# A change to a kernel

A Trainium2 kernel in Tile. Each change is traced through the code before it is run; then its result is given, and at the end why.

## The inputs

The reference program's inputs, by name, type and shape:

~~~text
x: float32 [4, 192, 128, 128]
L0_conv_w_qkv: float32 [768, 192, 1, 1]
L0_conv_w_dw: float32 [768, 1, 3, 3]
L0_conv_w_proj: float32 [192, 192, 1, 1]
L0_conv_w_fc1: float32 [12, 192, 1, 1]
L0_conv_b_fc1: float32 [12]
L0_conv_w_fc2: float32 [192, 12, 1, 1]
L0_conv_b_fc2: float32 [192]
L0_conv_temperature: float32 [8, 1, 1]
L1_conv_pos_w: float32 [192, 1, 3, 3]
L1_conv_pos_b: float32 [192]
L1_conv_qkv_w: float32 [576, 192]
L1_conv_proj_w: float32 [192, 192]
~~~

## The kernel

This version passes the check below. Parts that the changes do not touch are left out, as marked.

~~~python
from contextlib import ExitStack
import concourse.bass as bass
import concourse.tile as tile
from concourse import mybir
from concourse._compat import with_exitstack
F32 = mybir.dt.float32
BF16 = mybir.dt.bfloat16
AF = mybir.ActivationFunctionType
ALU = mybir.AluOpType
AX = mybir.AxisListType
B, C, H, W = 4, 192, 128, 128
HEADS0 = 8
CH0 = C // HEADS0
RED = 12
NPX = H * W
HALF = 96
G = 64
NG = 3
RB = 4
NB = H // RB
PX = RB * W
RING = 12
RING_V = 16
SPARE = 3
NT = 9
HD1 = 32
# ... lines 27 to 32 stand in the diff
    def __init__(self, change, change_rank):
        self.ops, self.pools = [], {}
        self.change, self.change_rank = change, change_rank
    def add(self, engine, rank, cost, run, after=(), shape=None, latency=LATENCY):
        op = dict(engine=engine, rank=rank, cost=cost, run=run, shape=shape, latency=latency, seq=len(self.ops))
        op.update(after=list(after), first=[], users=[], issued=[])
        self.ops.append(op)
        return op
    def hold(self, pool, bufs, first, last):
        self.pools.setdefault((pool, bufs), []).append((first, last))
    def order(self):
        import heapq
        for (_, bufs), held in self.pools.items():
            held.sort(key=lambda h: (h[0]["rank"], h[0]["seq"]))
            for i, (first, _) in enumerate(held):
                if i >= bufs:
                    first["after"] += held[i - bufs][1]
                if i and held[i - 1][0] is not first:
                    first["first"].append(held[i - 1][0])
        for op in self.ops:
            op["left"] = len(op["after"]) + len(op["first"])
            for o in op["after"]:
                o["users"].append(op)
            for o in op["first"]:
                o["issued"].append(op)
# ... lines 58 to 68 left out
        while events:
            now = events[0][0]
            while events and events[0][0] <= now:
                seq = heapq.heappop(events)[1]
                if seq >= 0:
                    ready[self.ops[seq]["engine"]].append(self.ops[seq])
            for engine, ops in ready.items():
                if not ops or free[engine] > now:
                    continue
# ... lines 78 to 84 left out
                out.append(op)
# ... lines 86 to 92 left out
def runs(n, dy, size, reflect):
    p, i = divmod(n, NB)
    out = []
    for o in range(RB):
        r = i * RB + o + dy
        if not 0 <= r < H:
            if not reflect:
                continue
            r = -r if r < 0 else 2 * (H - 1) - r
        at = (p * H + r) % size
# ... lines 103 to 109 left out
def reached(n, dy):
    p, i = divmod(n, NB)
    rows = [i * RB + o + dy for o in range(RB)]
    return {p * NB + (-r if r < 0 else 2 * (H - 1) - r if r >= H else r) // RB for r in rows if -4 < r < H + 3}
class Stage:
    def __init__(self, ctx, tc, prefix, sbuf, psum, pools={}, change=(0.13, 0.05)):
        self.nc, self.bufs = tc.nc, {**sbuf, **psum}
# ... lines 117 to 125 left out
    def tile(self, tag, key, shape=(128, PX), dtype=F32):
        t = self.tiles[key] = self.pools[tag].tile(list(shape), dtype, tag=tag, name="_".join(map(str, key)))
        return t
# ... lines 129 to 140 left out
        after = self.written[kind, m, n] + self.readers.get((kind, m, n - size // RB), [])
# ... lines 142 to 150 left out
FULL, COLS, ROWS, QUADS, QUARTERS = "128x128", "128x64", "64x128", "128x32", "64x64"
HALVES = [slice(0, G), slice(G, 128)]
EXTRA = 2 * B * CH0 + B
SM = EXTRA + B * 2 * CH0
XV = 8
GATE = "wl wl2 dwl fc1T bfc1 fc2T bfc2 eye wprojT".split()
SECOND = "wp1 wq1 wq2 wkv wkv2 wo wo2 posw posb pick order spread".split()
# ... lines 158 to 209 left out
PLACES = {
# ... lines 211 to 263 left out
    "store1": (9.7231, 0),
}
@with_exitstack
def channel_attention_then_dilated_attention(ctx: ExitStack, tc: tile.TileContext, d, out: bass.AP):
    nc = tc.nc
    x = d["x"]
    const = ctx.enter_context(tc.tile_pool(name="const", bufs=1))
    dram = ctx.enter_context(tc.tile_pool(name="dram", bufs=1, space=bass.MemoryType.DRAM))
    def load(pool, name):
        t = pool.tile(list(d[name].shape), d[name].dtype, tag=name, name=name)
        nc.sync.dma_start(t, d[name])
        return t
    mix1, mix2, biases = [], [], []
    for b in range(B):
        mix1.append(const.tile([128, C], F32, tag=f"mix1{b}", name=f"mix1{b}"))
# ... lines 279 to 290 stand in the diff
        for p in range(B // 2):
            xsum = gate_p.tile([128, 3, NB], F32, tag="xsum", name=f"xsum{p}")
            xcol = gate_p.tile([128, 3, 2, H], F32, tag="xcol", name=f"xcol{p}")
            xrow = gate_p.tile([128, 3, 3], F32, tag="xrow", name=f"xrow{p}")
            nc.gpsimd.memset(xrow, 0.0)
            sums.append((xsum, xcol, xrow))
        later = {}
        def load_later(name, pool):
            later[name] = load(pool, name)
        def load_mix(b):
            nc.sync.dma_start(mix2[b][0:G], d["wp2"])
        loads = [(load_later, n, gate_w) for n in GATE] + [(load_later, n, wts2) for n in SECOND]
        loads += [(load_mix, b) for b in range(B)]
        project(tc, x, load, loads, sums, qk_dram, v_dram, v2_dram)
        gates = [
            lambda ps, p=p: gate_bias(nc, gate_p, ps, p, *sums[p], *(later[n] for n in GATE), biases[p])
            for p in range(B // 2)
        ]
        channel_attention(tc, d, load, qk_dram, mix1, mix2, band_p, u_p, gates)
        w2 = {n: later[n] for n in SECOND}
    second_pass(tc, x, w2, xv_p, mix1, mix2, biases, v_dram, v2_dram, out)
def project(tc, x, load, other_loads, sums, qk_dram, v_dram, v2_dram):
    nc = tc.nc
    with ExitStack() as ctx:
        wts = ctx.enter_context(tc.tile_pool(name="p1w", bufs=1))
        wx, wx2, dwv = (load(wts, n) for n in ("wx", "wx2", "dwv"))
        stage = Stage(ctx, tc, "p1", dict(xt=4, xs=2, us=6, v=3, v2=3, side=3, ring=1), dict(pu=6, pa=1), change=(0.2, 3.9276))
# ... lines 318 to 320 left out
        ring.append(rings.tile([128, RING + SPARE, W + 2], F32, tag="ring2", name="ring2"))
        for r in ring:
            nc.gpsimd.memset(r[:, :, 0 : W + 2 : W + 1], 0.0)
        plan_projection(nc, stage, x, wx, wx2, dwv, vboth, ring, sums, qk_dram, v_dram, v2_dram)
        for i, run in enumerate(other_loads):
            stage.schedule.add("SP", 8 + i, 0.5, run)
        stage.run(tc)
def plan_projection(nc, stage, x, wx, wx2, dwv, vboth, ring, sums, qk_dram, v_dram, v2_dram):
# ... lines 329 to 331 left out
    def place(n):
        p, i = divmod(n, NB)
        return 2 * p, slice(i * RB, (i + 1) * RB)
    def loads(n):
        im0, rows = place(n)
        t = tile_of("xt", ("xt", n), (128, 3, PX))
        nc.sync.dma_start(t[:, 0:2, :], x[im0 : im0 + 2, 0:128, rows, :].rearrange("b c h w -> c b (h w)"))
        for im in range(2):
            nc.sync.dma_start(t[HALVES[im], 2, :], flat(x[im0 + im, 128:C, rows, :]))
        if n % 2:
            other = tile_of("xs", ("xs", n))
            for im in range(2):
                nc.sync.dma_start(other[HALVES[1 - im]], flat(x[im0 + im, 128:C, rows, :]))
    def first_half(n, mt):
        for im in range(2):
            pu = tile_of("pu", ("pu", n, mt, im))
            mm(pu, wx[:, mt * 128 : (mt + 1) * 128], tiles["xt", n][:, im, :], start=True, stop=False)
    def second_half(n, mt):
        for im in range(2):
            w = wx2[HALVES[im], mt * 128 : (mt + 1) * 128]
            mm(tiles["pu", n, mt, im], w, tiles["xt", n][HALVES[im], 2, :], start=False, stop=True)
    def shared_pair(n):
        for e in range(2):
            to = tile_of("pu", ("pu", n + e, 3, 2))
            of = tiles["xs", n + 1] if e else tiles["xt", n][:, 2, :]
            for im in range(2):
                half = HALVES[(im + e) % 2]
                mm(to[HALVES[im]], wx2[half, 2 * C + 128 :], of[half], start=True, stop=False)
    def shared_tile(n):
        for im in range(2):
            to = tiles["pu", n, 3, 2][HALVES[im]]
            mm(to, wx[:, 2 * C + 128 :], tiles["xt", n][:, im, :], start=False, stop=True)
    def qk_evict(n, mt, im):
        us = tiles.get(("us", n, mt)) or tile_of("us", ("us", n, mt), (128, RB, 2, W))
        nc.scalar.copy(us[:, :, im, :], rows3(tiles.pop(("pu", n, mt, im))))
# ... lines 367 to 373 stand in the diff
        at = n * RB % RING
        nc.scalar.copy(ring[m][:, at : at + RB, 1 : W + 1], rows3(tiles.pop(("pu", n, 3, m))))
    by_row = lambda a: a.rearrange("p r b w -> p (r b) w")
    def centre(n, shared):
        at = n * RB % RING
        if shared:
            to, of = rows3(tile_of("v2", ("v", n, True))), ring[2][:, at : at + RB, 1 : W + 1]
        else:
            to, of = tile_of("pa", ("pa", n), (128, RB, 2, W)), vboth[:, at : at + RB, :, 1 : W + 1]
            to, of = by_row(to), by_row(of)
        nc.scalar.activation(to, of, AF.Copy, scale=dwv[:, 2 if shared else 0, 4:5])
    def tap(n, t, last):
        acc = tiles["pa", n]
        to = tile_of("v", ("v", n, False), (128, RB, 2, W)) if last else acc
        for at, length, o in runs(n, t // 3 - 1, RING, False):
            nc.vector.scalar_tensor_tensor(
                by_row(to[:, o : o + length]),
# ... lines 391 to 396 left out
    def side(n, t):
        to = tile_of("side", ("side", n, t))
        for at, length, o in runs(n, t // 3 - 1, RING, False):
            nc.scalar.activation(
                rows3(to)[:, o : o + length, :],
# ... lines 402 to 405 left out
    def side_sum(n, t):
        v, z = rows3(tiles["v", n, True]), rows3(tiles.pop(("side", n, t)))
        reach = runs(n, t // 3 - 1, RING, False)
        rows = slice(reach[0][2], reach[-1][2] + reach[-1][1])
        nc.gpsimd.tensor_add(v[:, rows, :], v[:, rows, :], z[:, rows, :])
    def v_store(n, shared):
        im0, rows = place(n)
        t = tiles.pop(("v", n, shared))
        if not shared:
            by_channel = lambda a: a.rearrange("c h b w -> c (h b w)")
            nc.sync.dma_start(by_channel(v_dram[im0 // 2, :, rows]), by_channel(t))
            return
        for im in range(2):
            nc.sync.dma_start(flat(v2_dram[im0 + im, :, rows, :]), t[HALVES[im], :])
    def totals(n):
        p, i = divmod(n, NB)
        nc.vector.tensor_reduce(sums[p][0][:, :, i : i + 1], tiles["xt", n], AX.X, ALU.add)
    def edges(n, k):
        p, i = divmod(n, NB)
        nc.gpsimd.tensor_copy(
            sums[p][1][:, k, :, i * RB : (i + 1) * RB].rearrange("p c r -> p r c"),
            rows3(tiles["xt", n][:, k, :])[:, :, 0 : W : W - 1],
        )
    def edge_row(n, to, of):
        nc.vector.tensor_reduce(sums[n // NB][2][:, :, to : to + 1], tiles["xt", n][:, :, of : of + W], AX.X, ALU.add)
    def at(name, n, k=0):
        first, step = PLACES1.get(name) or PLACES1[f"{name}_{n % 2}"]
        return n + first + step * k
    load_ops, pairs = {}, {}
    def plan_products(n):
        if n % 2 == 0:
            for m in (n, n + 1):
                load_ops[m] = add("SP", at("loads", m), 0.5, (loads, m), latency=6.0)
            two = [load_ops[n], load_ops[n + 1]]
            pairs[n] = pairs[n + 1] = add("PE", at("shared_pair", n), 0.86, (shared_pair, n), two, QUARTERS)
# ... lines 441 to 444 left out
        for mt in range(4):
            kind = "_v" if mt == 3 else mt
            first, second = (first_half_v, second_half_v) if mt == 3 else (first_half, second_half)
# ... lines 448 to 458 left out
        last = add("PE", at("shared1", n), 0.86, (shared_tile, n), [shared], COLS)
# ... lines 460 to 480 left out
    def plan_conv(n):
# ... lines 482 to 491 left out
        prev = first = add("ACT", at("centre1", n), 0.66, (centre, n, True))
        stage.read("u", 2, n, 0, first)
        for j, t in enumerate(AROUND):
# ... lines 495 to 499 left out
        hold("v2", first, store)
# ... lines 501 to 505 left out
def gate_bias(nc, st, ps_g, p, xsum, xcol, xrow, wl, wl2, dwl, fc1T, bfc1, fc2T, bfc2, wprojI, wprojT, bias):
    if p == 0:
        nc.vector.tensor_add(wprojI, wprojI, wprojT)
    small = lambda shape, name: st.tile(shape, F32, tag=name, name=f"{name}{p}")
    sums = lambda name: ps_g.tile([128, SM], F32, tag="sm", name=name)
# ... lines 511 to 515 left out
    cut = small([128, 3, 3, 2], "cut")
    nc.vector.tensor_sub(reach[:, :, :, 1], tot.unsqueeze(2).to_broadcast([128, 3, 3]), xrow)
    for e, c in enumerate((1, 0)):
        nc.vector.tensor_copy(cut[:, :, :, e], col[:, :, c : c + 1].to_broadcast([128, 3, 3]))
        nc.vector.tensor_sub(cut[:, :, 0, e], cut[:, :, 0, e], xcol[:, :, c, H - 1])
        nc.vector.tensor_sub(cut[:, :, 2, e], cut[:, :, 2, e], xcol[:, :, c, 0])
        nc.vector.tensor_sub(reach[:, :, :, 2 * e], reach[:, :, :, 1], cut[:, :, :, e])
    yield
    taps = lambda a: a.rearrange("p y x -> p (y x)")
    lt = small([HALF, 2, 2, NT], "lt")
    for im in range(2):
        half = slice(im * G, (im + 1) * G)
        pl = sums(f"pl{p}_{im}")[:HALF, : 2 * NT].rearrange("p (m t) -> p m t", m=2)
        for m in range(2):
            cols = slice(m * HALF, (m + 1) * HALF)
            nc.tensor.matmul(pl[:, m, :], wl[:, cols], taps(reach[:, im]), start=True, stop=False)
            nc.tensor.matmul(pl[:, m, :], wl2[half, cols], taps(reach[half, 2]), start=False, stop=True)
        nc.vector.tensor_mul(lt[:, :, im, :], pl, dwl)
    pool = small([HALF, 2, 2], "pool")
    nc.vector.reduce_sum(pool, lt, axis=AX.X)
    nc.vector.tensor_scalar_mul(pool, pool, 1.0 / NPX)
    yield
    pf = sums(f"pf{p}")[:RED, :2]
# ... lines 539 to 542 left out
    yield
    pf2 = sums(f"pf2{p}")[:HALF, :4].rearrange("p (m b) -> p m b", m=2)
    for m in range(2):
        nc.tensor.matmul(pf2[:, m, :], fc2T[:, m * HALF : (m + 1) * HALF], hid, start=True, stop=True)
    gate, sig = small([HALF, 2, 2], "gate"), small([HALF, 2, 2], "sig")
    nc.vector.tensor_add(gate, pf2, bfc2.unsqueeze(2).to_broadcast([HALF, 2, 2]))
    nc.scalar.activation(sig, gate, AF.Sigmoid)
    nc.vector.tensor_mul(gate, gate, sig)
    yield
    pb = sums(f"pb{p}")[:, :NG]
    for im in range(2):
        half = slice(im * G, (im + 1) * G)
        for to, cols in ((pb[:, im : im + 1], slice(0, 128)), (pb[half, 2:3], slice(128, C))):
            for s in range(2):
                nc.tensor.matmul(to, wprojI[:, s, cols], gate[:, s, im : im + 1], start=s == 0, stop=s == 1)
    nc.vector.tensor_copy(bias, pb)
def channel_attention(tc, d, load, qk_dram, mix1, mix2, band_p, u_p, gates):
    nc = tc.nc
    with ExitStack() as ctx:
        q_p = ctx.enter_context(tc.tile_pool(name="paq", bufs=1))
        k_p = ctx.enter_context(tc.tile_pool(name="pak", bufs=1))
        wts = ctx.enter_context(tc.tile_pool(name="paw", bufs=1))
        cut_p = ctx.enter_context(tc.tile_pool(name="pac", bufs=1))
        st = ctx.enter_context(tc.tile_pool(name="pas", bufs=1))
        fin = ctx.enter_context(tc.tile_pool(name="paf", bufs=1))
        ps_c = ctx.enter_context(tc.tile_pool(name="papc", bufs=6, space=bass.MemoryType.PSUM))
        ps_g = ctx.enter_context(tc.tile_pool(name="papg", bufs=1, space=bass.MemoryType.PSUM))
        ps_s = ctx.enter_context(tc.tile_pool(name="paps", bufs=1, space=bass.MemoryType.PSUM))
# ... lines 571 to 623 stand in the diff
            nc.vector.tensor_mul(flat[:, :, 1:5:3], flat[:, :, 1:5:3], flat[:, :, 1:5:3])
            nc.vector.tensor_add(sqf, flat[:, :, 1], flat[:, :, 4])
# ... lines 626 to 676 stand in the diff
                gram.rearrange("p b (c w) -> p b c w", w=4),
                same.unsqueeze(1).unsqueeze(1).to_broadcast([HALF, B, CH0, 4]),
            )
            part = st.tile([HALF, B * CH0], F32, tag="part", name=f"part{hd}")
            nc.vector.reduce_sum(part, kept.rearrange("p b c w -> p (b c) w"), axis=AX.X)
            two = 2 * CH0
# ... lines 683 to 689 stand in the diff
                pick_row = same_row[:, r : r + 1].unsqueeze(1).to_broadcast([two, B, CH0])
                nc.vector.tensor_mul(to, extra[:, :, r * CH0 : (r + 1) * CH0], pick_row)
            nc.vector.tensor_add(own, own, other)
            sm = sums[:CH0]
            nc.tensor.matmul(sm[:, : B * CH0], fold, part, start=True, stop=False)
            nc.tensor.matmul(
                sm[:, : B * CH0], fold_rows, own.rearrange("p b c -> p (b c)"), start=False, stop=True
            )
            nc.tensor.matmul(
                sm[:, B * CH0 : 2 * B * CH0], ones[:, :CH0], sk.rearrange("p b c -> p (b c)"), start=True, stop=True
            )
            for b in range(B):
                nc.tensor.matmul(
                    sm[:, 2 * B * CH0 + b : 2 * B * CH0 + b + 1], sq[:, b, :], ones[:, :1], start=True, stop=True
                )
            by_image = lambda a: a.rearrange("p (b c) -> p b c", b=B)
            nc.vector.tensor_copy(logits[:, :, hd, :], by_image(sm[:, : B * CH0]))
            nc.vector.tensor_copy(nk[:, :, hd, :], by_image(sm[:, B * CH0 : 2 * B * CH0]))
            nc.vector.tensor_copy(nq[:, :, hd], sm[:, 2 * B * CH0 : EXTRA])
        def finish(hd):
            rows, norm_q, norm_k = logits[:, :, hd, :], nq[:, :, hd], nk[:, :, hd, :]
            wide = lambda a: a.unsqueeze(2).to_broadcast([CH0, B, CH0])
            for a in (norm_q, norm_k):
                nc.scalar.activation(a, a, AF.Sqrt)
            yield
            for a in (norm_q, norm_k):
                nc.vector.tensor_scalar_max(a, a, 1e-12)
                nc.vector.reciprocal(a, a)
            nc.vector.tensor_mul(norm_q, norm_q, tempr[:, hd : hd + 1].to_broadcast([CH0, B]))
            nc.vector.tensor_mul(rows, rows, norm_k)
            nc.vector.tensor_mul(rows, rows, wide(norm_q))
            top, tot = (fin.tile([CH0, B], F32, tag=t, name=f"{t}{hd}") for t in ("top", "tot"))
            nc.vector.tensor_reduce(top, rows, AX.X, ALU.max)
            nc.vector.tensor_sub(rows, rows, wide(top))
            nc.scalar.activation(rows, rows, AF.Exp)
            yield
            nc.vector.reduce_sum(tot, rows, axis=AX.X)
# ... lines 727 to 732 stand in the diff
                pm = ps_g.tile([HALF, B, HALF], F32, tag="gram", name=f"pm{hd}_{b}")
                two = pm.rearrange("p b c -> p (b c)")[:CH0].rearrange("p (h o) -> p h o", h=2)
                for e in range(2):
                    nc.tensor.matmul(two[:, e, :], logits[:, b + e, hd, :], wph[:, hd, :], start=True, stop=True)
                nc.vector.tensor_copy(mixed[:, b : b + 2, :], two)
            for b in range(B):
                if low:
                    nc.sync.dma_start(mix1[b][hd * CH0 : hd * CH0 + low], mixed[:low, b, :])
                if low < CH0:
                    at = G + hd * CH0 + low - 128
                    nc.sync.dma_start(mix2[b][at : at + CH0 - low], mixed[low:, b, :])
        pending = [gate(ps_s) for gate in gates]
        def step():
            while pending:
                try:
# ... lines 748 to 764 stand in the diff
        pool = lambda name, bufs, **kw: ctx.enter_context(tc.tile_pool(name=name, bufs=bufs, **kw))
        stage = Stage(
            ctx,
            tc,
            "p2",
            dict(
                xv=XV, y=3, y2=3, prod=4, middle=2, side=1, moved=1, term=4, acc=4, o=3, s_sb=1, e=2, mx=2, sm=2, e_sb=2,
            ),
            dict(pc=2, ex=2, q=1, pa=1, sc=1),
            dict(xv=xv_p),
            (0.12, 1.6704),
        )
        add, hold, tile_of, tiles = stage.schedule.add, stage.hold, stage.tile, stage.tiles
        fill, read, repeat, written = stage.fill, stage.read, stage.repeat, stage.written
        rings = pool("p2r", 1)
        wp1, wq1, wq2, wkv, wkv2, wo, wo2, posw, posb, pick, order, spread = (w2[n] for n in SECOND)
        nc.vector.tensor_scalar_add(posw[:, :, 4], posw[:, :, 4], 1.0)
        def ring_of(name, rows, width):
            return rings.tile([128, rows + SPARE, width], F32, tag=name, name=name)
# ... lines 784 to 789 left out
        def at(name, n, k=0):
            first, step = PLACES[name]
            return n + first + step * k
        mm = nc.tensor.matmul
        def loads(n, j, im):
            p, i = divmod(n, NB)
            rows = slice(i * RB, (i + 1) * RB)
            flat = lambda a: a.rearrange("c h w -> c (h w)")
            t = tile_of("xv", ("xv", n, j, im))
            if j < 2:
                of = v_dram[p, :, rows, im, :] if j else x[2 * p + im, 0:128, rows, :]
                nc.sync.dma_start(rows3(t), of)
                return
            for e, of in enumerate((x[2 * p + im, 128:C], v2_dram[2 * p + im])):
                nc.sync.dma_start(t[HALVES[e]], flat(of[:, rows, :]))
        def h_product(n, m, j):
            p = n // NB
            ps = tile_of("pc", ("ph", n, m)) if j == 0 else tiles["ph", n, m]
            for im in range(2):
                if m < 2 and m != im:
                    continue
                w = (wp1, mix1[2 * p + im], mix2[2 * p + im])[j]
                to, cols = (ps, slice(0, 128)) if m < 2 else (ps[HALVES[im]], slice(128, C))
                mm(to, w[:, cols], tiles["xv", n, j, im], start=j == 0, stop=j == 2)
        def h_evict(n, m):
            at = n * RB % RING
            nc.scalar.activation(
                hring[m][:, at : at + RB, 1 : W + 1],
                rows3(tiles.pop(("ph", n, m))),
# ... lines 819 to 821 left out
        def plan_h(n):
            loaded = [
# ... lines 824 to 826 left out
            used = [[[], []] for _ in range(3)]
            for m in range(3):
                us, shape = (0.86, FULL) if m < 2 else (0.96, COLS)
                ops = [add("PE", at(f"h_product{m}", n, j), us, (h_product, n, m, j), shape=shape) for j in range(3)]
                for j, op in enumerate(ops):
                    op["after"] += ops[j - 1 : j] if j else []
                    for im in range(2):
                        if m in (im, 2):
                            op["after"].append(loaded[j][im])
# ... lines 836 to 844 left out
        def centre(n):
            at = n * RB % RING
            to, of = tile_of("pa", ("pa", n), (128, RB, 2, W)), hboth[:, at : at + RB, :, 1 : W + 1]
# ... lines 848 to 850 left out
        def tap(n, t, last):
            acc = tiles["pa", n]
            to = tile_of("y", ("y", n), (128, RB, 2, W)) if last else acc
# ... lines 854 to 865 left out
        def moved(n, k, t):
            to = tile_of("moved", ("moved", n), (128, 2, RB, 2, W)) if k == 0 else tiles["moved", n]
# ... lines 868 to 874 left out
        def moved_sum(n, k):
            reach = runs(n, MOVED[1 - k] // 3 - 1, RING, False)
            flat = lambda a: a[:, reach[0][2] : reach[-1][2] + reach[-1][1]].rearrange("p r b w -> p (r b w)")
            of = tiles["moved", n]
            nc.gpsimd.dma_start(flat(tiles["y", n] if k else of[:, 0]), flat(of[:, 1 - k]), accum_op=ALU.add)
        def side(n, ty, tx):
            key = ("side", n, ty)
            to = tile_of("middle" if ty == 1 else "side", key, (128, 3, PX)) if tx == 0 else tiles[key]
# ... lines 883 to 907 left out
        def plan_conv(n):
# ... lines 909 to 916 left out
            two, mvs = prev, []
# ... lines 918 to 921 left out
            both = summed_by_transfer(at("moved_sum0", n), 4.0, (moved_sum, n, 0), mvs)
            both = summed_by_transfer(at("moved_sum1", n), 4.0, (moved_sum, n, 1), [both, two])
            hold("moved", mvs[0], both)
            firsts, sums = {}, []
# ... lines 926 to 938 left out
        def kv_product(n, pair, j):
            w = wkv[:, pair, :]
            for im in range(2):
                key = ("pkv", n, pair, im)
                if j == 0:
                    mm(rows3(tile_of("pc", key)), w, tiles["y", n, im], start=True, stop=False)
                else:
                    half = HALVES[im]
# ... lines 947 to 951 left out
        def kv_evict(n, pair, im, e, kind, g):
            _, _, rows, pad = ring_rows(n, kind, g)
            nc.scalar.copy(rows[HALVES[im], :, pad : pad + W], rows3(tiles["pkv", n, pair, im])[HALVES[e]])
        def reflect(n, kind, g):
            _, _, rows, pad = ring_rows(n, kind, g)
# ... lines 957 to 959 left out
        def plan_kv(n, y):
            used = []
            for pair in (0, 1, 2):
# ... lines 963 to 973 left out
                for e, (kind, g) in enumerate(groups):
                    ring, size, _, _ = ring_rows(n, kind, g)
# ... lines 976 to 982 left out
        def windows(ring, size, n, g, t):
            dil = g + 1
            dy, dx = (t // 3 - 1) * dil, (t % 3) * dil
# ... lines 986 to 994 left out
        def prod(n, g, ty):
            to = tile_of("prod", ("prod", n, g, ty), (128, 3, PX))
# ... lines 997 to 1015 left out
        def plan_scores(n, y):
# ... lines 1017 to 1028 left out
            for row in range(7):
                of = prods[4 * row // 3 : min(4 * row + 3, NG * NT - 1) // 3 + 1]
# ... lines 1031 to 1047 left out
        def by_pixel(n):
            s_sb = tiles.pop(("s_sb", n))
            st = tile_of("sc", ("st", n))[:, : RB * NS].rearrange("p (r c) -> p r c", c=NS)
            tiles["st", n] = st
# ... lines 1052 to 1057 left out
            nc.vector.tensor_sub(by_tap(e), by_tap(tiles.pop(("st", n))), wide(tiles.pop(("mx", n))))
# ... lines 1059 to 1079 left out
        def plan_softmax(n, picks):
# ... lines 1081 to 1087 left out
            st = then("PE", 0.9, by_pixel, FULL)
# ... lines 1089 to 1109 left out
        def term(n, g, t):
            ex = tiles.pop(("ex", n, g, t))
            to = tile_of("term", ("term", n, g, t)) if t else tile_of("acc", ("acc", n, g))
# ... lines 1113 to 1116 left out
        def out_product(n, m, g):
            if g == 0:
                for e in range(2 - m):
                    tile_of("pc", ("po", n, m, e))
# ... lines 1121 to 1124 left out
            for im in range(2):
                half = HALVES[im]
# ... lines 1127 to 1129 left out
        def store(n, m, e):
            p, i = divmod(n, NB)
            rows = slice(i * RB, (i + 1) * RB)
# ... lines 1133 to 1138 left out
        def plan_mixed(n, w):
            sums, spreads = [], []
            for g in range(NG):
                exs, prev = [], None
                for t in range(NT):
# ... lines 1144 to 1148 left out
                    if t == 0:
                        first = prev = tm
# ... lines 1151 to 1157 left out
            for m in range(2):
# ... lines 1159 to 1164 left out
                for e in range(2 - m):
                    ev = add("ACT", at(f"outev{m}", n, e), 0.58, (out_evict, n, m, e), ops[-1:])
                    hold("pc", ops[0], ev)
                    st = add("SP", at(f"store{m}", n, e), 0.3, (store, n, m, e), [ev], latency=5.0)
                    hold("o", ev, st)
            for g in range(NG):
                hold("acc", sums[g][0], *[op for op in used if op])
        ys = {}
        reads = {}
        for n in range(2 * NB + 2):
# ... lines 1175 to 1180 left out
            if n >= 2:
                b = n - 2
                used, picks = plan_scores(b, ys[b])
                first, two, _, _ = ys.pop(b)
                hold("y", two, *(reads[b] + used))
                hold("y2", first, *(reads.pop(b) + used))
                plan_mixed(b, plan_softmax(b, picks))
        stage.run(tc)
def _shapes_only():
    import numpy as np
    f = np.float32
    eye = np.eye(C, dtype=f).reshape(2, HALF, C).transpose(1, 0, 2)
    pick = np.zeros((128, QR + 32), f)
    pick[np.arange(128), QR + np.arange(128) // HD1] = 1
    order = np.zeros((128, NS), f)
    for col in range(NS):
        order[col // 4 % 4 * 32 + col // 16 * 4 + col % 4, col] = 1
    spread = np.zeros((3, NT, 4, NT, 4, HD1), f)
# ... lines 1199 to 1203 left out
    return {
        "same": np.tile(np.eye(4, dtype=f), (CH0, 1)),
        "same_row": np.repeat(np.eye(2, dtype=f), CH0, axis=0),
        "fold": np.repeat(np.eye(CH0, dtype=f), 4, axis=0),
        "fold_rows": np.tile(np.eye(CH0, dtype=f), (2, 1)),
        "ones": np.ones((128, CH0), f),
        "ident": np.eye(128, dtype=f),
        "eye": eye,
        "pick": pick,
        "order": order,
        "spread": spread.reshape(NS, NT, 128).astype(bf),
    }
def _laid_out(inputs):
    import numpy as np
    a = {k: np.asarray(v) for k, v in inputs.items()}
    wq = a["L0_conv_w_qkv"][:, :, 0, 0]
    dw = a["L0_conv_w_dw"][:, 0].reshape(4 * C, NT)
    wproj = a["L0_conv_w_proj"][:, :, 0, 0]
    w1 = a["L1_conv_qkv_w"]
    def halves(w):
        return w.reshape(2, HALF, -1).transpose(1, 0, 2)
    def twice(w):
        g = w.reshape(NG, G, -1).transpose(1, 0, 2)
        return np.concatenate([g, g])
    def both(w):
        n = w.shape[1] // G
        z = np.zeros((2, G, n, 2, G), w.dtype)
        for im in range(2):
            z[im, :, :, im] = w.reshape(G, n, G)
        return z.reshape(128, n, 128)
    q1, k1, v1 = w1.T[:, :C], w1.T[:, C : 2 * C], w1.T[:, 2 * C :]
    kv1 = np.concatenate([k1[:, :128], v1[:, :128], k1[:, 128:], v1[:, 128:]], axis=1).reshape(C, 3, 128)
    def rest(w):
# ... lines 1237 to 1247 stand in the diff
                cuttaps[r + dy, c, :, :, r, c] = taps[c::CH0, dy, :]
    wx = wq[: 3 * C].T
    out = {
        "x": a["x"],
        "wx": wx[:128],
        "wx2": rest(wx),
        "bands": bands,
        "cuttaps": cuttaps.reshape(4 * CH0, 2 * HEADS0, 3, 2 * CH0),
        "wl": wq[3 * C :].T[:128],
        "wl2": rest(wq[3 * C :].T),
        "dwl": halves(dw[3 * C :]),
        "wprojT": halves(wproj.T),
        "fc1T": halves(a["L0_conv_w_fc1"][:, :, 0, 0].T),
        "bfc1": a["L0_conv_b_fc1"].reshape(RED, 1),
        "fc2T": a["L0_conv_w_fc2"][:, :, 0, 0].T,
        "bfc2": a["L0_conv_b_fc2"].reshape(2, HALF).T,
        "temp": np.broadcast_to(a["L0_conv_temperature"].reshape(1, HEADS0), (CH0, HEADS0)),
        "wph": wproj.T.reshape(HEADS0, CH0, C).transpose(1, 0, 2),
        "dwv": by_tile(dw[2 * C : 3 * C]),
        "wp1": wproj.T[:128],
        "wp2": wproj.T[128:],
        "posw": by_tile(a["L1_conv_pos_w"].reshape(C, NT)),
        "posb": by_tile(a["L1_conv_pos_b"].reshape(C, 1))[:, :, 0],
        "wq1": q1[:128],
        "wq2": both(q1[128:]),
# ... lines 1273 to 1275 left out
        "wo2": np.stack([both(w) for w in a["L1_conv_proj_w"].T[:, 128:].reshape(NG, G, G)], axis=1)[:, :, 0],
        **_shapes_only(),
    }
    return {k: np.ascontiguousarray(v) for k, v in out.items()}
def build(arrays):
    import concourse.bacc as bacc
    nc = bacc.Bacc("TRN2", target_bir_lowering=False, num_devices=1, dynamic_dma_scratch_size=4096)
    d = {
        n: nc.dram_tensor(f"in_{n}", a.shape, mybir.dt.from_np(a.dtype), kind="ExternalInput").ap()
        for n, a in arrays.items()
    }
    out = nc.dram_tensor("out_0", (B, C, H, W), F32, kind="ExternalOutput").ap()
# ... lines 1288 to 1296 left out
~~~

## The check

Each version is built for the chip and then run in the instruction-level simulator with its race detector on. The run must end, and the outputs must be finite and agree with the reference within bounds. A version can fail by a data race, a semaphore race, a deadlock, NaN or inf, wrong values, a read of memory that it has not written, or a refusal by the build. The simulator fills memory that was never written with NaN and refuses most reads of bytes that still belong to an earlier tile. Tile gives a tile its slot at its first write; tiles of one tag take their slots in the order in which the code first writes them, while other ready work may be reordered; a deadlock over slots is found when the kernel is built. The race detector takes semaphore waits and drains, with what follows from them, as order. Queue order serves between TensorE's matmuls and transposes, except in the row-tile case below; on another engine it does not order a compute instruction's write after an earlier compute instruction's read, whatever the distance. It also counts as data races, when nothing orders them, two engines on one PSUM bank and 32-partition quadrant, reads included; two matmuls from different row tiles of one tiling mode into one bank and quadrant; and two Pool instructions in which different Q7 cores both read or both write the same 16 partitions, the cores being counted from each operand's start partition. A wait on an engine's compute instruction covers its earlier compute instructions. Most reads of SBUF or PSUM bytes last written under another tensor's name are refused, padding included.

## Change 1, to the kernel above

~~~diff
--- before.py
+++ after.py
@@ -27,6 +27,7 @@
 NS = NG * NT * 4
 GT = NT * 4
 QR = 28
+STRIP = 32
 ENGINES = "PE DVE POOL ACT SP DMA".split()
 class Schedule:
     LATENCY = 0.2
@@ -279,12 +280,12 @@
         mix2.append(const.tile([128, C], F32, tag=f"mix2{b}", name=f"mix2{b}"))
     for p in range(B // 2):
         biases.append(const.tile([128, NG], F32, tag=f"bias{p}", name=f"bias{p}"))
-    qk_dram = dram.tile([2 * C, H, B, W], F32, tag="qk_dram", name="qk_dram")
+    qk_dram = dram.tile([H, 2 * C, B, W], F32, tag="qk_dram", name="qk_dram")
     v_dram = dram.tile([B // 2, 128, H, 2, W], F32, tag="v_dram", name="v_dram")
     v2_dram = dram.tile([B, G, H, W], F32, tag="v2_dram", name="v2_dram")
     wts2, xv_p = (ctx.enter_context(tc.tile_pool(name=n, bufs=k)) for n, k in (("p2w", 1), ("p2xv", XV)))
     with ExitStack() as early:
-        band_p, u_p = (early.enter_context(tc.tile_pool(name=n, bufs=k)) for n, k in (("pab", 3), ("pau", 4)))
+        band_p, u_p = (early.enter_context(tc.tile_pool(name=n, bufs=k)) for n, k in (("pab", 2), ("pau", 2)))
         gate_w = early.enter_context(tc.tile_pool(name="p1g", bufs=1))
         gate_p = early.enter_context(tc.tile_pool(name="p1s", bufs=2))
         sums = []
@@ -367,7 +368,7 @@
     def qk_store(n, mt):
         im0, rows = place(n)
         nc.sync.dma_start(
-            qk_dram[mt * 128 : (mt + 1) * 128, rows, im0 : im0 + 2, :].rearrange("c h b w -> c h (b w)"),
+            qk_dram[rows, mt * 128 : (mt + 1) * 128, im0 : im0 + 2, :].rearrange("h c b w -> c h (b w)"),
             tiles.pop(("us", n, mt)).rearrange("p h b w -> p h (b w)"),
         )
     def v_evict(n, m):
@@ -571,53 +572,52 @@
         logits = fin.tile([CH0, B, HEADS0, CH0], F32, tag="logits", name="logits")
         nq = fin.tile([CH0, B, HEADS0], F32, tag="nq", name="nq")
         nk = fin.tile([CH0, B, HEADS0, CH0], F32, tag="nk", name="nk")
-        half = CH0 // 2
         def shifted(dx):
             return slice(max(0, 1 - dx), min(W, W + 1 - dx)), slice(max(0, dx - 1), min(W, W + dx - 1))
-        def convolved(hd, which, pool):
-            c0 = which * C + hd * CH0
-            full = pool.tile([128, B, W // 4, CH0, 4], F32, tag="conv", name=f"conv{which}_{hd}")
-            stats = st.tile([128, B, CH0, 6], F32, tag=f"stats{which}", name=f"stats{which}_{hd}")
-            for c2 in range(0, half, 2):
-                band = band_p.tile([128, 2, 2, 3, G], F32, tag="band", name=f"band{which}_{hd}_{c2}")
-                u = u_p.tile([128, 2, 2, B * W], F32, tag="u", name=f"u{which}_{hd}_{c2}")
-                for e in range(2):
-                    first = c0 + e * half + c2
-                    nc.sync.dma_start(band[HALVES[e], e], d["bands"][:, first : first + 2])
-                    for r in range(2):
-                        to = (r + e) % 2 * G
-                        nc.sync.dma_start(
-                            u[to : to + G, e],
-                            qk_dram[first : first + 2, r * G : (r + 1) * G].rearrange("c h b w -> h c (b w)"),
-                        )
-                for e in range(2):
-                    nc.gpsimd.tensor_copy(band[HALVES[1 - e], e], band[HALVES[e], e])
-                    for r in range(2):
-                        cut = G - 1 - r * (G - 1)
-                        nc.gpsimd.memset(band[HALVES[(r + e) % 2], e, :, :, cut : cut + 1], 0.0)
-                for c in range(2):
-                    pcs = [
-                        ps_c.tile([128, B, W], F32, tag="pc", name=f"pc{which}_{hd}_{c2}_{c}_{e}") for e in range(2)
-                    ]
-                    for dx in (1, 0, 2):
-                        to, of = shifted(dx)
-                        for e in range(2):
-                            for r in range(2):
-                                at = slice((r + e) % 2 * G, (r + e) % 2 * G + G)
-                                nc.tensor.matmul(
-                                    pcs[e][r * G : (r + 1) * G, :, to],
-                                    band[at, e, c, dx, :],
-                                    u[at, e, c, :].rearrange("p (b w) -> p b w", w=W)[:, :, of],
-                                    start=dx == 1,
-                                    stop=dx == 2,
-                                )
-                    for e in range(2):
-                        ch = e * half + c2 + c
-                        nc.scalar.copy(full[:, :, :, ch, :], pcs[e].rearrange("p b (v w) -> p b v w", w=4))
-                        for b in range(B):
-                            of = pcs[e][:, b, :] if hd or which else full[:, b, :, ch, :]
-                            nc.vector.bn_stats(stats[:, b, ch, :], of)
-                step()
+        def loaded(hd, which, j):
+            c0 = which * C + hd * CH0 + j
+            few = band_p.tile([STRIP, 4, 2, 3, STRIP], F32, tag="few", name=f"few{which}_{hd}_{j}")
+            nc.sync.dma_start(
+                few.rearrange("p e c x m -> p e (c x m)"),
+                d["bands"][:, which * C + hd * CH0 : which * C + (hd + 1) * CH0]
+                .rearrange("p (e c) x m -> p e (c x m)", e=4)[:, :, j * 3 * STRIP : (j + 2) * 3 * STRIP],
+            )
+            u = u_p.tile([128, 4, 2, B * W], F32, tag="u", name=f"u{which}_{hd}_{j}")
+            for e in range(4):
+                turn = e * STRIP
+                for to, of in ((slice(turn, 128), slice(0, 128 - turn)), (slice(0, turn), slice(128 - turn, 128))):
+                    if of.start == of.stop:
+                        continue
+                    first = c0 + e * (CH0 // 4)
+                    nc.sync.dma_start(
+                        u[to, e].rearrange("p c w -> p (c w)"),
+                        qk_dram[of, first : first + 2].rearrange("h c b w -> h (c b w)"),
+                    )
+            band = band_p.tile([128, 4, 2, 3, STRIP], F32, tag="band", name=f"band{which}_{hd}_{j}")
+            if (hd, which) == (0, 0) and j < 4:
+                nc.gpsimd.memset(band, 0.0)
+            for i in range(4):
+                group = slice(i * STRIP, (i + 1) * STRIP)
+                nc.gpsimd.tensor_copy(band[group, :, :, :, 1 : STRIP - 1], few[:, :, :, :, 1 : STRIP - 1])
+                for e, m in ((i, 0), ((i + 1) % 4, STRIP - 1)):
+                    nc.gpsimd.tensor_copy(band[group, e, :, :, m : m + 1], few[:, e, :, :, m : m + 1])
+            return band, u
+        def convolve(band, u, e, c, pc, dx):
+            to, of = shifted(dx)
+            for r in range(4):
+                at = slice((r + e) % 4 * STRIP, (r + e) % 4 * STRIP + STRIP)
+                nc.tensor.matmul(
+                    pc[r * STRIP : (r + 1) * STRIP, :, to],
+                    band[at, e, c, dx, :],
+                    u[at, e, c, :].rearrange("p (b w) -> p b w", w=W)[:, :, of],
+                    start=dx == 1,
+                    stop=dx == 2,
+                )
+        def evicted(full, stats, ch, pc):
+            nc.scalar.copy(full[:, :, :, ch, :], pc.rearrange("p b (v w) -> p b v w", w=4))
+            for b in range(B):
+                nc.vector.bn_stats(stats[:, b, ch, :], full[:, b, :, ch, :])
+        def squares(hd, which, stats):
             flat = stats.rearrange("p b c s -> p (b c) s")
             sq = st.tile([128, B, CH0], F32, tag=f"sq{which}", name=f"sq{which}_{hd}")
             sqf = sq.rearrange("p b c -> p (b c)")
@@ -626,51 +626,69 @@
             nc.vector.tensor_scalar_mul(sqf, sqf, float(W // 2))
             nc.vector.tensor_add(sqf, sqf, flat[:, :, 2])
             nc.vector.tensor_add(sqf, sqf, flat[:, :, 5])
-            return full, sq
-        def cut_rows(hd, sums):
-            pcut = ps_c.tile([128, B, W], F32, tag="pc", name=f"pcut{hd}")
+            return sq
+        def cut_taps(hd):
+            both = []
+            for which in range(2):
+                t = cut_p.tile([4 * CH0, 3, 2 * CH0], F32, tag=f"taps{which}", name=f"cuttaps{which}_{hd}")
+                nc.sync.dma_start(t, d["cuttaps"][:, which * HEADS0 + hd])
+                both.append(t)
+            return both
+        def cut_loaded(hd, edge):
+            us = []
             for which in range(2):
                 c0 = which * C + hd * CH0
-                u = cut_p.tile([4 * CH0, B * W], F32, tag=f"u{which}", name=f"cut{which}_{hd}")
+                u = cut_p.tile([4 * CH0, B * W], F32, tag=f"u{which}", name=f"cut{which}_{hd}_{edge}")
+                first = (edge + 1) * STRIP - 2
                 for r in range(4):
                     nc.sync.dma_start(
                         u[r * CH0 : (r + 1) * CH0],
-                        qk_dram[c0 : c0 + CH0, G - 2 + r].rearrange("c b w -> c (b w)"),
+                        qk_dram[first + r, c0 : c0 + CH0].rearrange("c b w -> c (b w)"),
                     )
-                taps = cut_p.tile([4 * CH0, 3, 2 * CH0], F32, tag=f"taps{which}", name=f"cuttaps{which}_{hd}")
-                nc.sync.dma_start(taps, d["cuttaps"][:, which * HEADS0 + hd])
-                for dx in (1, 0, 2):
-                    to, of = shifted(dx)
+                us.append(u)
+            return us
+        def cut_convolved(hd, edge, us, taps):
+            pcut = ps_c.tile([128, B, W], F32, tag="pc", name=f"pcut{hd}_{edge}")
+            for dx in (1, 0, 2):
+                to, of = shifted(dx)
+                for which in range(2):
                     nc.tensor.matmul(
                         pcut[which * G : which * G + 2 * CH0, :, to],
-                        taps[:, dx, :],
-                        u.rearrange("p (b w) -> p b w", w=W)[:, :, of],
+                        taps[which][:, dx, :],
+                        us[which].rearrange("p (b w) -> p b w", w=W)[:, :, of],
                         start=dx == 1,
                         stop=dx == 2,
                     )
-            s_cut = cut_p.tile([128, B, W], F32, tag="s_cut", name=f"s_cut{hd}")
-            if hd == 0:
+            s_cut = cut_p.tile([128, B, W], F32, tag=f"s_cut{edge % 2}", name=f"s_cut{hd}_{edge}")
+            if hd == 0 and edge < 2:
                 nc.gpsimd.memset(s_cut, 0.0)
             for which in range(2):
                 rows = slice(which * G, which * G + 2 * CH0)
                 nc.scalar.copy(s_cut[rows], pcut[rows])
-            turned = ps_c.tile([128, B, 128], F32, tag="pc", name=f"turned{hd}")
+            return s_cut
+        def cut_turned(hd, edge, s_cut):
+            turned = ps_c.tile([128, B, 128], F32, tag="pc", name=f"turned{hd}_{edge}")
             for b in range(B):
                 nc.tensor.transpose(turned[:, b, :], s_cut[:, b, :], ident)
-            cut = cut_p.tile([128, B, 2, G], F32, tag="cut", name=f"cutT{hd}")
-            nc.scalar.copy(cut.rearrange("p b k c -> p b (k c)"), turned)
-            square = cut_p.tile([128, B, 2, G], F32, tag="square", name=f"square{hd}")
+            cut = cut_p.tile([128, B, 2, 2 * CH0], F32, tag=f"cut{edge}", name=f"cutT{hd}_{edge}")
+            nc.scalar.copy(cut, turned.rearrange("p b (k c) -> p b k c", k=2)[:, :, :, : 2 * CH0])
+            return cut
+        def cut_squares(hd, edge, cut, sums):
+            square = cut_p.tile([128, B, 2, 2 * CH0], F32, tag="square", name=f"square{hd}_{edge}")
             nc.vector.tensor_mul(square, cut, cut)
             for which, sq in enumerate(sums):
                 for r in range(2):
                     nc.vector.tensor_add(sq, sq, square[:, :, which, r * CH0 : (r + 1) * CH0])
-            return cut
-        def products(hd, q, sq, k, sk, cut):
+        def products(hd, q, sq, k, sk, cuts, s_cut):
             gram = ps_g.tile([HALF, B, HALF], F32, tag="gram", name=f"gram{hd}")
             for b in range(B):
                 for v in range(W // 4):
                     four = lambda a: a[:, b, v].rearrange("p c w -> p (c w)")
                     nc.tensor.matmul(gram[:, b, :], four(q), four(k), start=v == 0, stop=v == W // 4 - 1)
+                if b == 0:
+                    cuts.append(cut_turned(hd, 2, s_cut))
+                    for edge, cut in enumerate(cuts):
+                        cut_squares(hd, edge, cut, (sq, sk))
             kept = st.tile([HALF, B, CH0, 4], F32, tag="kept", name=f"kept{hd}")
             nc.vector.tensor_mul(
                 kept,
@@ -683,7 +701,10 @@
             sums = ps_s.tile([128, SM], F32, tag="sm", name=f"sm{hd}")
             extra = sums[:two, EXTRA:].rearrange("p (b c) -> p b c", b=B)
             for b in range(B):
-                nc.tensor.matmul(extra[:, b, :], cut[:, b, 0, :two], cut[:, b, 1, :two], start=True, stop=True)
+                for edge, cut in enumerate(cuts):
+                    nc.tensor.matmul(
+                        extra[:, b, :], cut[:, b, 0], cut[:, b, 1], start=edge == 0, stop=edge == 2
+                    )
             own = st.tile([two, B, CH0], F32, tag="own", name=f"own{hd}")
             other = st.tile([two, B, CH0], F32, tag="other", name=f"other{hd}")
             for r, to in enumerate((own, other)):
@@ -727,6 +748,7 @@
             nc.vector.reciprocal(tot, tot)
             nc.vector.tensor_mul(rows, rows, wide(tot))
             yield
+            yield
             mixed = fin.tile([CH0, B, C], F32, tag="mixed", name=f"mixed{hd}")
             low = min(max(128 - hd * CH0, 0), CH0)
             for b in range(0, B, 2):
@@ -748,17 +770,45 @@
                     return next(pending[0])
                 except StopIteration:
                     pending.pop(0)
-        for hd in range(HEADS0):
-            q, sq = convolved(hd, 0, q_p)
-            if hd == 0:
-                same, same_row, fold, fold_rows, ones, ident, wph, tempr = (
-                    load(wts, n) for n in "same same_row fold fold_rows ones ident wph temp".split()
-                )
-            k, sk = convolved(hd, 1, k_p)
-            products(hd, q, sq, k, sk, cut_rows(hd, (sq, sk)))
+        def head(hd):
+            fulls, stats = [], []
+            for which, pool in enumerate((q_p, k_p)):
+                fulls.append(pool.tile([128, B, W // 4, CH0, 4], F32, tag="conv", name=f"conv{which}_{hd}"))
+                stats.append(st.tile([128, B, CH0, 6], F32, tag=f"stats{which}", name=f"stats{which}_{hd}"))
+            order = sorted((0.75 * n + k, n, dx) for n in range(2 * CH0) for k, dx in enumerate((1, 0, 2)))
+            sources, pcs, sums, us, taps, s_cuts, cuts = {}, {}, [], [], [], [], []
+            for _, n, dx in order:
+                which, j, e = n // CH0, n % CH0 // 4, n % 4
+                if dx == 1:
+                    if n % 8 == 0:
+                        sources[n // 8] = loaded(hd, which, j)
+                    if n in (12, 28, 44):
+                        edge = len(us)
+                        taps = taps or cut_taps(hd)
+                        us.append(cut_loaded(hd, edge))
+                    pcs[n] = ps_c.tile([128, B, W], F32, tag="pc", name=f"pc{hd}_{n}")
+                convolve(*sources[n // 8], e, j % 2, pcs[n], dx)
+                if dx != 2:
+                    continue
+                evicted(fulls[which], stats[which], e * (CH0 // 4) + j, pcs.pop(n))
+                if n % 4 == 3:
+                    step()
+                if n in (14, 30, 46):
+                    s_cuts.append(cut_convolved(hd, len(s_cuts), us[len(s_cuts)], taps))
+                if n in (18, 34):
+                    cuts.append(cut_turned(hd, len(cuts), s_cuts[len(cuts)]))
+                if n % CH0 == CH0 - 1:
+                    sums.append(squares(hd, which, stats[which]))
+            products(hd, fulls[0], sums[0], fulls[1], sums[1], cuts, s_cuts[2])
             pending.append(finish(hd))
-        while pending:
-            step()
+        same, same_row, fold, fold_rows, ones, ident, wph, tempr = (
+            load(wts, n) for n in "same same_row fold fold_rows ones ident wph temp".split()
+        )
+        with tc.manual_schedule(engines={mybir.EngineType.PE}):
+            for hd in range(HEADS0):
+                head(hd)
+            while pending:
+                step()
 def second_pass(tc, x, w2, xv_p, mix1, mix2, biases, v_dram, v2_dram, out):
     nc = tc.nc
     with ExitStack() as ctx:
@@ -1237,11 +1287,11 @@
         return np.concatenate([w[128:], w[128:]])
     def by_tile(w):
         return np.stack([w[:128], w[:128], rest(w)], axis=1)
-    bands = np.zeros((G, 2 * C, 3, G), dw.dtype)
+    bands = np.zeros((STRIP, 2 * C, 3, STRIP), dw.dtype)
     taps = dw[: 2 * C].reshape(2 * C, 3, 3)
     cuttaps = np.zeros((4, CH0, 2 * HEADS0, 3, 2, CH0), dw.dtype)
     for dy in range(3):
-        o = np.arange(max(0, 1 - dy), min(G, G + 1 - dy))
+        o = np.arange(max(0, 1 - dy), min(STRIP, STRIP + 1 - dy))
         bands[o + dy - 1, :, :, o] = taps[:, dy, :]
         for r in range(2):
             for c in range(CH0):
~~~

### Trace

1. The hunks, in order.
- `STRIP = 32`: new constant.
- `qk_dram` becomes `[H, 2C, B, W]`; pools `pab` 3→2 slots, `pau` 4→2.
- `qk_store`: indices swapped to the new layout.
- `convolved` splits into `loaded`, `convolve`, `evicted`, `squares`: new tag `few`, `band` `[128,4,2,3,32]`, `u` `[128,4,2,512]`, 32×32 PE tiles into `pc`.
- `cut_rows` splits into five functions for three edges: tags `u0/u1`, `taps0/1`, `s_cut0/1`, `cut0..2`, `square`.
- `products`: `extra` accumulates over three edges.
- `finish`: one more `yield`.
- `head`: sorted interleave of 48 channels under `tc.manual_schedule` for PE.
- Host: `bands` shrinks to 32×32.

2. Layout and indices. `loaded` runs at `n % 8 == 0`, so n = 0, 8, 16 give j = 0, 2, 4 for q, and n = 24, 32, 40 the same for k. `few` takes `j*96:(j+2)*96` of 576 columns per e; j = 4 ends at 576. `u[:, e]` starts at channel `c0 + 6e`, where `c0` includes j, and `evicted` writes channel `e*6 + j` with `c = j % 2`. For n = 47: which = 1, j = 5, e = 3, channel 23, source `sources[5]` with c = 1. For e = 1, rows 0–95 go to partitions 32–127 and rows 96–127 to 0–31, so strip r sits on group (r+1)%4, which equals `at`. The empty piece at e = 0 is skipped. The indices agree.

3. Edge rows. The copy with `(i, 0)` gives column 0 only where group = e, which is r = 0. The copy with `((i+1)%4, 31)` gives column 31 only where group = (3+e)%4, which is r = 3. Output rows 31/32, 63/64 and 95/96 must therefore come out zero. `cut_loaded` reads rows 30–33, 62–65 and 94–97 and supplies those six rows. The arithmetic holds provided the other edge columns of `band` contain zero.

4. Who writes those columns? Per group i, a `band` tile receives columns 1–30 for all e, column 0 for one e and column 31 for one e. Six (e, column) pairs per group are left to `nc.gpsimd.memset(band, 0.0)`, guarded by `(hd, which) == (0, 0) and j < 4`.
- `band0_0_0`: memset, first slot.
- `band0_0_2`: memset, second slot.
- `band0_0_4`: no memset; with 2 slots it takes the slot of `band0_0_0`.

`convolve` reads `band[at, e, c, dx, :]`, all 32 columns. At n = 16 (e = 0, c = 0, dx = 1), r = 0 reads partitions 0–31. Column 0 there is written (i = 0, e = 0). Column 31 of group 0 is written only for e = 1. So column 31 for e = 0 was last written under the name `band0_0_0`. The value is still 0.0, but the check refuses most reads of bytes last written under another tensor's name, padding included. No printed line writes those bytes under `band0_0_4`. The removed code covered the whole tile on every trip with a DMA and a copy per `e`. This read occurs on every schedule, and for every later `band` tile.

5. `s_cut`. The memset under `hd == 0 and edge < 2` covers `s_cut0_0` and `s_cut0_1`. `s_cut0_2` reuses tag `s_cut0` and writes only partitions 0–47 and 64–111, while `nc.tensor.transpose` reads all 128. This is the same kind of read, met in `products(0)`, after n = 16. The old code had this shape through a transpose and passed, so some leniency exists there. Whether it extends to an ordinary matmul's stationary operand, the Trainium skill does not say. It lowers the certainty of step 4 and does not close it.

6. PSUM row tiles. The four matmuls of one `convolve` call use row tiles (r+e)%4 and write quadrant r: four row tiles, four quadrants. The three dx calls for one n repeat the same pairing, so each quadrant sees one row tile. The Trainium skill, "PSUM — Partial Sum Buffer", states that `first_mm` clears bits per bank and written quadrant only, so four `start=dx == 1` matmuls in one bank leave each other alone. Different n hold different `pc` tiles of 2048 bytes, a bank each. In `pcut` the two groups write partitions 0–47 and 64–111, quadrants 0–1 and 2–3, from operands that both start at partition 0. Starts at 96 are legal by the Trainium skill, "TensorE: Matmul & The Clock Gate", which lists 0/32/64/96. No bank conflict arises here.

7. Accumulation groups. `extra[:, b]` runs edges 0, 1, 2 to the end before b+1 starts. `cut_turned(hd, 2)` sits between gram groups b = 0 and b = 1 and writes a `pc` bank, not `gram`. `cut[:, b, 0]` is `[128, 48]`, matching `two = 48`. `bn_stats` now reads `full` in SBUF after the ACT copy, so only ACT reads `pc`.

8. Slots under fixed PE order. Channel n opens at 0.75n and closes at 0.75n+2, so when n opens, n−1 and n−2 are open and n−3 has closed: three `pc` tiles, plus at most `pcut` and `turned`, against 6 slots. `sources[g]` needs the slot of g−2, whose last matmul (n = 8g−9) precedes n = 8g−1 in PE order. Tags `u0/u1` are loaded at n = 12, 28, 44 and consumed at 14, 30, 46. `s_cut0` is turned at 18 before edge 2 rewrites it at 46. `conv` of head hd+1 waits on gram matmuls already issued. Twelve steps per head finish both gates by step 9 of head 0 and each `finish` by step 5, before `products` claims `sm` and `gram`. Each wait points backward in PE order. The body of `manual_schedule` is not printed.

9. Pool neighbours. The 128-partition memset has core 2 write partitions 32–47, and the copy into group 1 has core 0 write them. Within one tile the bytes overlap, so Tile records a write-after-write dependency. The memset of `band0_0_2` against copies into `band0_0_0` shares no bytes; whether Tile inserts a wait there is not printed. This stays a possible race, not a certain one. All reads of `few` start at partition 0 and use cores 0–1.

10. Space. `pab` grows from 9216 to 12288 bytes, `pau` stays at 32768, and `pac` grows by 2048 + 2560 − 512 = 4096. The total cannot be formed, since other tile shapes are left out.

11. Weighing. Indices, accumulation flags and slot order close. The read in step 4 is certain on every schedule and comes at n = 16 of head 0, ahead of the `s_cut0_2` read. The Pool pairing of step 9 and a refusal for space are only possible. The forecast is a refused read of column 31 of `band0_0_4`, still holding the bytes of `band0_0_0`. The main doubt is the leniency noted in step 5, under which the version could pass.

Verdict before the run: it reads memory that it has not written, or goes out of bounds (chance of passing: 27 in 100).

### Result

The version was refused by the build.

~~~text
ValueError: Not enough space for pool "paf" with 9.1875 kb per partition, max_allocated=0 in MemoryType.SB. There was 2.3125 kb per partition left
  Pool allocated at kernel.py:568
  line 1344, in kernel: nc = build(arrays)
  line 1339, in build: channel_attention_then_dilated_attention(tc, d, out)
~~~

## Trying a fix

The message says that pool `paf` wants 9.1875 kb per partition (`logits`, `nk`, `mixed` at 3072 bytes, `nq` at 128, `top` and `tot` padded to 32) where 2.3125 kb is left: 7040 bytes short. The change added 7168 bytes. `few` beside `band`, two slots each, takes `pab` from 9216 to 12288; in `pac`, the second `s_cut` tag adds 2048, three `cut` tags add 2560 and `square` gives back 512. The kernel before therefore had 128 bytes spare. A repair must free 7040. Loading `band` directly, with its unused edge columns zeroed on the host, drops both `few` slots: 6144. Each `s_cut` is turned (n = 18, 34, `products`) before the next edge is evicted, so one tag suffices: 2048 more. Direct loading also rewrites every band column, which removes the doubt of step 4.

~~~diff
--- before.py
+++ after.py
@@ -577,7 +577,7 @@
         def loaded(hd, which, j):
             c0 = which * C + hd * CH0 + j
-            few = band_p.tile([STRIP, 4, 2, 3, STRIP], F32, tag="few", name=f"few{which}_{hd}_{j}")
+            band = band_p.tile([128, 4, 2, 3, STRIP], F32, tag="band", name=f"band{which}_{hd}_{j}")
             nc.sync.dma_start(
-                few.rearrange("p e c x m -> p e (c x m)"),
+                band.rearrange("p e c x m -> p e (c x m)"),
                 d["bands"][:, which * C + hd * CH0 : which * C + (hd + 1) * CH0]
                 .rearrange("p (e c) x m -> p e (c x m)", e=4)[:, :, j * 3 * STRIP : (j + 2) * 3 * STRIP],
@@ -594,12 +594,4 @@
                         qk_dram[of, first : first + 2].rearrange("h c b w -> h (c b w)"),
                     )
-            band = band_p.tile([128, 4, 2, 3, STRIP], F32, tag="band", name=f"band{which}_{hd}_{j}")
-            if (hd, which) == (0, 0) and j < 4:
-                nc.gpsimd.memset(band, 0.0)
-            for i in range(4):
-                group = slice(i * STRIP, (i + 1) * STRIP)
-                nc.gpsimd.tensor_copy(band[group, :, :, :, 1 : STRIP - 1], few[:, :, :, :, 1 : STRIP - 1])
-                for e, m in ((i, 0), ((i + 1) % 4, STRIP - 1)):
-                    nc.gpsimd.tensor_copy(band[group, e, :, :, m : m + 1], few[:, e, :, :, m : m + 1])
             return band, u
         def convolve(band, u, e, c, pc, dx):
@@ -660,6 +652,6 @@
                         stop=dx == 2,
                     )
-            s_cut = cut_p.tile([128, B, W], F32, tag=f"s_cut{edge % 2}", name=f"s_cut{hd}_{edge}")
-            if hd == 0 and edge < 2:
+            s_cut = cut_p.tile([128, B, W], F32, tag="s_cut", name=f"s_cut{hd}_{edge}")
+            if hd == 0 and edge == 0:
                 nc.gpsimd.memset(s_cut, 0.0)
             for which in range(2):
@@ -1297,4 +1289,12 @@
             for c in range(CH0):
                 cuttaps[r + dy, c, :, :, r, c] = taps[c::CH0, dy, :]
+    bands = np.tile(bands, (4, 1, 1, 1)).reshape(4, STRIP, 2 * HEADS0, 4, CH0 // 4, 3, STRIP)
+    for i in range(4):
+        for e in range(4):
+            if e != i:
+                bands[i, :, :, e, :, :, 0] = 0
+            if e != (i + 1) % 4:
+                bands[i, :, :, e, :, :, STRIP - 1] = 0
+    bands = bands.reshape(4 * STRIP, 2 * C, 3, STRIP)
     wx = wq[: 3 * C].T
     out = {
~~~

The patch frees 8192 bytes, so `paf` finds 10.3125 kb for its 9.1875, with 1152 bytes over. The `band` values equal those that the copies built, and its slot waits still point backward in PE order. The single `s_cut` slot keeps its zero rows from one memset, the pattern that the earlier kernel passed with. The remaining risk is a fault that the space refusal hid, in the interleaved PE order or in the accumulation of `extra`. Chance of passing: 72 in 100.

The patched version passed the check.

The run confirms that the freed bytes suffice; it was not run on a chip. The patch cures the fault for the check. It gives up the second `s_cut` slot, so an edge's eviction waits for the previous turn. It also gives up the Pool copies from `few`: the host array `bands` holds four times the bytes, and each `band` load moves four times the bytes that a `few` load moved. No run tested either hunk alone, and step 4's read never ran.

## Why change 1 failed

The rule is that each pool must fit in the SBUF left per partition when it is allocated. It comes from the build's message. The pool refused need not be the one that grew: `paf` is unchanged and is only the last SBUF pool opened in `channel_attention`. Before the change, 128 spare bytes were all that protected it. The `s_cut` read through the transpose remains and passes the check.

On a chip. The build refuses this version, so no program exists and nothing reaches a chip.

The trace in hindsight. Step 10 counted the growth correctly (3072 + 4096), then stopped: "The total cannot be formed". A lower bound could be formed from printed shapes, in bytes per partition: `paq` and `pak` together 98304, `pau` 32768, `p2xv` 16384, `pac` 15488, `pab` 12288, `paf` 9408, `pas` 8064, and at least 7584 for `p2w`, 6912 for `p1s`, 6656 for `paw`, 6144 for `const` and 5376 for `p1g`. The sum is 225376.

The Trainium skill, "SBUF — State Buffer", gives 224 KiB active. Less `dynamic_dma_scratch_size=4096`, the limit is likely 225280. The bound already exceeds it before `wkv`, `wkv2`, `wo` and the small tiles are added.

Step 11 then called a refusal for space "only possible" and ranked the read of step 4 first. A build refusal comes before any simulated read, so that ranking was wrong. The patched version loads every `band` column under its own name, so its pass leaves step 4 undecided.

To carry over. When a change adds tags, slots or bytes per tile to SBUF pools, add up every pool open in that phase. A lower bound from the known shapes, set against the active size less the scratch, can settle a build refusal before any run-time fault is ranked.
